# A change to a kernel

A Trainium2 kernel in raw Bass. Each change is traced through the code before it is run; then its result is given, and at the end why.

## The inputs

From the reference program:

~~~python
kernel_name = 'mk_decoder_preln_d1_seqx_r8_0eb1ec'
~~~

The reference program's inputs, by name, type and shape:

~~~text
x: float32 [32, 56, 128]
ctx_1024: float32 [32, 1500, 128]
L0_attn_W_ih: float32 [80, 128]
L0_attn_W_hh: float32 [80, 20]
L0_attn_b_ih: float32 [80]
L0_attn_b_hh: float32 [80]
L0_attn_W_mu: float32 [3, 20]
L0_attn_b_mu: float32 [3]
L0_attn_W_sig: float32 [1, 20]
L0_attn_b_sig: float32 [1]
L0_xattn_WQ: float32 [128, 1024]
L0_xattn_WK: float32 [128, 1024]
L0_xattn_WV: float32 [128, 1024]
L0_xattn_WO: float32 [1024, 128]
L0_xattn_bO: float32 [128]
L0_ffn_W_router: float32 [128, 4]
L0_ffn_W1: float32 [4, 128, 512]
L0_ffn_b1: float32 [4, 512]
L0_ffn_Wo: float32 [512, 128]
L0_ffn_bo: float32 [128]
L0_ffn_ln_gamma: float32 [128]
L0_ffn_ln_beta: float32 [128]
~~~

## The kernel

This version passes the check below. Parts that the changes do not touch are left out, as marked.

~~~python
from contextlib import ExitStack
import concourse.bass as bass
from concourse import mybir
F32 = mybir.dt.float32
F32R = mybir.dt.float32r
I32 = mybir.dt.int32
ALU = mybir.AluOpType
ACT = mybir.ActivationFunctionType
AX = mybir.AxisListType
def decoder_layer(nc, x, ctx_1024, W_ih, W_hh, b_ih, b_hh, W_mu, b_mu, W_sig, b_sig,
                  WQ, WK, WV, WO, bO, W_router, W1, b1, Wo, bo, ln_gamma, ln_beta, out):
    B, S, D = x.shape
    L = ctx_1024.shape[1]
    PE = W_hh.shape[1]
    NB = W_mu.shape[0]
    E, _, FF = W1.shape
    DK = 64
    H = WQ.shape[1] // DK
    TOK = 2 * S
    PAIRS = B // 2
    CH = 12
    CR = L // CH
    HQ = H * S
    HALF = HQ // 2
# ... lines 25 to 30 left out
    G4 = 4
    MB = FF // 128
    GROUPS = PAIRS // G4
# ... lines 34 to 40 stand in the diff
            return stack.enter_context(nc.sbuf_tensor(name, shape, dt))
        ps = stack.enter_context(nc.psum_tensor("ps", [128, 8, 512], F32))
        score_ps = [ps[0:CR, 2 * n:2 * n + 2, 0:HALF] for n in range(2)]
        usum_ps = ps[:, 4:6, 0:HALF]
        SIDE = 6
        resid = sb("resid", [TOK, PAIRS * D])
        resid_k = resid[:].rearrange("p (k d) -> p k d", k=PAIRS)
        xnorm = sb("xnorm", [TOK, PAIRS, D])
        xT = sb("xT", [D, PAIRS, TOK])
        ident = sb("ident", [128, 128])
        ones = sb("ones", [128, 128])
        ones_r = sb("ones_r", [128, 128], F32R)
        qk_w = sb("qk_w", [D, H, D])
        vo_w = sb("vo_w", [D, H, D])
        bO_row = sb("bO_row", [1, D])
# ... lines 56 to 62 stand in the diff
        veps = sb("veps", [TOK, PAIRS])
        rstd = sb("rstd", [TOK, PAIRS])
        minus_half = sb("minus_half", [TOK, PAIRS])
        ctx_raw = [sb(f"ctx_raw{n}", [128, CH * D]) for n in range(2)]
        ctx_in = [r[0:CR, :].rearrange("p (c d) -> p c d", c=CH) for r in ctx_raw]
        ctx_hi = [sb(f"ctx_hi{n}", [CR, CH, D], F32R) for n in range(2)]
        ctx_lo = [sb(f"ctx_lo{n}", [CR, CH, D], F32R) for n in range(2)]
        ctxT_hi = [sb(f"ctxT_hi{n}", [D, L], F32R) for n in range(2)]
        ctxT_lo = [sb(f"ctxT_lo{n}", [D, L], F32R) for n in range(2)]
        q_hi = [sb(f"q_hi{n}", [D, HQ], F32R) for n in range(2)]
        q_lo = [sb(f"q_lo{n}", [D, HQ], F32R) for n in range(2)]
        p_hi = [sb(f"p_hi{n}", [CR, 2, HALF], F32R) for n in range(3)]
        p_lo = [sb(f"p_lo{n}", [CR, 2, HALF], F32R) for n in range(3)]
        max_diag = sb("max_diag", [128, HQ], F32R)
# ... lines 77 to 84 left out
        at = [0]
        def cut(size, parts=128):
            at[0] += size
            assert at[0] <= ARENA
            return arena[0:parts, at[0] - size:at[0]]
# ... lines 90 to 94 left out
        at[0] = 0
# ... lines 96 to 124 left out
        rel = cut(TOK, TOK)
        causal = cut(TOK, TOK)
# ... lines 127 to 132 stand in the diff
        wq_raw = ctx_raw[1][:, 0:H * DK]
        wk_raw = w1_sb[:].rearrange("p e f -> p (e f)")[:, 0:H * DK]
# ... lines 135 to 153 stand in the diff
            "biased_cleared lstm_w_ps lstm_w_sb "
            "ln_step ln_var rstd_done ln_done xT_ps xT_sb ones_r_made "
# ... lines 156 to 158 left out
            "turned_w turned_w_sb folded folded_sb bits_set "
# ... lines 160 to 174 stand in the diff
        CP = 4
        PC = CH // CP
        def side_work(i, k):
# ... lines 178 to 191 stand in the diff
                        count[letter] += 1
            return rows
        def bank_read(what, which, i, k):
# ... lines 195 to 201 stand in the diff
            else:
# ... lines 203 to 211 left out
        def sequence(eng, period):
            for k in range(2):
                period(0, k)
            with eng.Fori(1, PAIRS - 1) as i:
                for k in range(2):
# ... lines 217 to 222 stand in the diff
        block = stack.enter_context(nc.Block())
        @block.sync
        def _(sp):
            sp.dma_start(resid_k, x.rearrange("b s d -> (b s) d").rearrange("(k p) d -> p k d", p=TOK)).then_inc(s["x_in"], 16)
            sp.dma_start(w_in[0:4 * PE, :], W_ih).then_inc(s["lstm_w_in"], 16)
            sp.dma_start(w_hh_in[0:4 * PE, :], W_hh).then_inc(s["lstm_w_in"], 16)
            sp.dma_start(w_head_in[0:NB, :], W_mu).then_inc(s["lstm_w_in"], 16)
            sp.dma_start(w_head_in[NB:NB + 1, :], W_sig).then_inc(s["lstm_w_in"], 16)
            need(sp, "biased_cleared", 2)
            sp.dma_start(headT[PE:PE + 1, 0:NB], b_mu.rearrange("(a n) -> a n", a=1)).then_inc(s["bias_in"], 16)
            sp.dma_start(headT[PE:PE + 1, NB:NB + 1], b_sig.rearrange("(a n) -> a n", a=1)).then_inc(s["bias_in"], 16)
            sp.dma_start(whhT[PE:PE + 1, :], b_ih.rearrange("(a n) -> a n", a=1)).then_inc(s["bias_in"], 16)
            sp.dma_start(whhT[PE + 1:PE + 2, :], b_hh.rearrange("(a n) -> a n", a=1)).then_inc(s["bias_in"], 16)
            sp.dma_start(wq_raw, WQ).then_inc(s["attn_w_in"], 16)
            sp.dma_start(wk_raw, WK).then_inc(s["attn_w_in"], 16)
            sp.dma_start(wv_raw, WV).then_inc(s["attn_w_in"], 16)
            sp.dma_start(wo_raw[:], WO.rearrange("(c p) n -> p c n", p=128)).then_inc(s["attn_w_in"], 16)
            sp.dma_start(bO_row[:], bO.rearrange("(a n) -> a n", a=1)).then_inc(s["attn_w_in"], 16)
            sp.dma_start(ctx_in[0], ctx_1024[0].rearrange("(p c) d -> p c d", p=CR)).then_inc(s["ctx_in0"], 16)
# ... lines 242 to 249 stand in the diff
            out_k = out.rearrange("b s d -> (b s) d").rearrange("(k p) d -> p k d", p=TOK)
            for g in range(GROUPS):
                need(sp, "out_made", g + 1)
                sp.dma_start(out_k[:, G4 * g:G4 * g + G4, :], o_sb[:, g % 2]).then_inc(s[f"out_stored{g % 2}"], 16)
            for n in range(2):
                sp.wait_ge(s[f"out_stored{n}"], 16 * (GROUPS // 2))
        @block.gpsimd
        def _(pool):
# ... lines 258 to 264 left out
            g.memset(ident[:], 0.0).then_inc(s["identity_made"], 1)
            pool.wait_ge(s["identity_made"], 1)
            g.affine_select(out=ident[:], in_=ident[:], compare_op=ALU.not_equal, fill=1.0, base=0,
# ... lines 268 to 280 stand in the diff
            g.memset(pos[:, 1:2], -float(S)).then_inc(s["rel_made"], 1)
            pool.wait_ge(s["rel_made"], 1)
            g.affine_select(out=pos[:, 1:2], in_=pos[:, 1:2], compare_op=ALU.is_ge, fill=0.0, base=-S,
                            pattern=[[0, 1]], channel_multiplier=1).then_inc(s["rel_made"], 1)
# ... lines 285 to 287 left out
            g.affine_select(out=causal_v, in_=causal_v, compare_op=ALU.is_ge, fill=0.0, base=0,
                            pattern=[[-S, 2], [-1, S]], channel_multiplier=1).then_inc(s["causal_made"], 1)
# ... lines 290 to 295 left out
            g.affine_select(out=pick_b, in_=pick_b, compare_op=ALU.is_ge, fill=0.0, base=0,
                            pattern=[[-PAIRS, 2], [0, S]], channel_multiplier=1).then_inc(s["picks_made"], 1)
            g.affine_select(out=pick_k, in_=pick_k, compare_op=ALU.not_equal, fill=1.0, base=0,
                            pattern=[[-1, PAIRS]], channel_multiplier=1).then_inc(s["picks_made"], 1)
            pool.wait_ge(s["picks_made"], 4)
            g.affine_select(out=pick_b, in_=pick_b, compare_op=ALU.is_ge, fill=0.0, base=PAIRS - 1,
# ... lines 302 to 307 stand in the diff
                need(pool, "weighted", CH * (nb - 1))
                g.tensor_tensor(ctx_hi[k][:, chunks, :], ctx_in[k][:, chunks, :], ones[0:CR, None, :].to_broadcast((CR, PC, D)), ALU.mult).then_inc(s["ctx_hi_done"], 1)
                need(pool, "ctx_hi_done", CP * nb + part + 1)
                g.tensor_tensor(ctx_lo[k][:, chunks, :], ctx_in[k][:, chunks, :], ctx_hi[k][:, chunks, :].bitcast(F32),
                                ALU.subtract).then_inc(s["ctx_lo_done"], 1)
            for part in range(CP):
                context_halves(0, 0, part)
            for q in range(GROUPS):
# ... lines 316 to 324 stand in the diff
                    need(pool, "prob_done", CH * b + j + 1)
                    summed = prob_sum[:, :, k, :]
                    chunk = [probs[n].rearrange("p a (h q) -> p (a h) q", h=HB) for n in range(3)]
                    if j == 1:
                        if k == 0:
                            need(pool, "sums_ps", 4 * i)
                        g.tensor_tensor(summed, chunk[0], chunk[1], ALU.add).then_inc(s["prob_added"], 1)
                    else:
                        need(pool, "prob_added", (CH - 1) * b + j - 1)
# ... lines 334 to 345 stand in the diff
            pe.wait_ge(s["identity_made"], 2)
# ... lines 347 to 349 left out
            tr(ps[0:PE, 3, 256:256 + NB + 1], w_head_in[0:NB + 1, :], ident[0:NB + 1, 0:NB + 1]).then_inc(s["lstm_w_ps"], 1)
            def turn_tokens(banks, count, q):
                pe.wait_ge(s["ln_done"], GROUPS * (count - 1) + q + 1)
                for t in range(G4):
                    m = tr(ps[:, banks[q], t * TOK:(t + 1) * TOK], xnorm[:, G4 * q + t, :], ident[0:TOK, 0:TOK])
                m.then_inc(s["xT_ps"], 1)
# ... lines 356 to 395 left out
            def fold(f):
                need(pe, "turned_w_sb", f + 1)
                need(pe, "folded_sb", 2 * f)
                for n in range(2):
                    part = slice(DK * n, DK * n + DK)
# ... lines 401 to 406 stand in the diff
                    if which == 0:
# ... lines 408 to 430 left out
                elif what == "project":
# ... lines 432 to 434 left out
                    for n in range(4):
# ... lines 436 to 441 stand in the diff
                               xT[:, bass.ds(i + 1, 1), :].rearrange("p k t -> p (k t)"), start=True, stop=True)
# ... lines 443 to 527 left out
            def period(i, k):
# ... lines 529 to 537 left out
                for j in range(CH):
# ... lines 539 to 544 left out
                    for half in range(2):
                        if j or not first:
                            weigh(*behind, half)
                        beside(j, 2 + half)
            sequence(pe, period)
            for half in range(2):
                weigh(B - 1, 1, CH - 1, half)
            for n in range(4):
                if n >= 2:
                    need(pe, "recip_done", 4 * (PAIRS - 1) + n - 1)
                side("sums", n, SIDE + n % 2, PAIRS, 0)
            for n in range(4):
                if n < 2:
                    need(pe, "recip_done", 4 * (PAIRS - 1) + n + 3)
# ... lines 559 to 607 stand in the diff
            ctx_pairs = ctx_1024.rearrange("(i n) (p c) d -> n p i (c d)", n=2, p=CR)
# ... lines 609 to 613 left out
            def copy_tokens(banks, count, q):
                need(act, "xT_ps", GROUPS * (count - 1) + q + 1)
                a(xT[:, G4 * q:G4 * q + G4, :].rearrange("d k t -> d (k t)"), ps[:, banks[q], 0:GT], ACT.Copy).then_inc(s["xT_sb"], 1)
            act.wait_ge(s["lstm_w_ps"], 1)
            need(act, "biased_cleared", 2)
# ... lines 619 to 624 stand in the diff
                copy_tokens(TOKEN_BANKS[0], 1, q)
# ... lines 626 to 720 left out
            def take_u(i, k):
                need(act, "weighted", CH * (2 * i + k))
# ... lines 723 to 728 stand in the diff
                last = isinstance(i, int) and i == PAIRS - 1 and k == 1
                for j in range(CH):
# ... lines 731 to 734 left out
                    a(probs[j % 3], score_ps[j % 2], ACT.Exp, scale=SCALE).then_inc(s["prob_done"], 1)
# ... lines 736 to 746 left out
                    for what, which, bank in slot_work(i, k, j):
                        if what == "turn":
                            turned_hi(i, k, which, bank)
                        elif what == "spread":
# ... lines 751 to 776 stand in the diff
        @block.vector
        def _(dve):
            v = nc.vector
            ln_steps = [0]
            def norm_step(m):
# ... lines 782 to 809 stand in the diff
            def then(m):
# ... lines 811 to 931 left out
            def add_heads(pair, which, bank):
# ... lines 933 to 936 left out
                for n in range(4):
# ... lines 938 to 945 left out
                    else:
                        m = v.scalar_tensor_tensor(tile, product, scale, tile, ALU.mult, ALU.add)
                    m.then_inc(s["head_added"], 1)
# ... lines 949 to 954 stand in the diff
                        turned_lo(i, k, which, bank)
                    elif what == "max":
                        read_max(i, k, which, bank)
                    elif what == "sums":
# ... lines 959 to 964 stand in the diff
            query_lo(-1, 1)
            need(dve, "bO_added", 1)
            def period(i, k):
                b = 2 * i + k
                first = isinstance(i, int) and i == 0 and k == 0
                last = isinstance(i, int) and i == PAIRS - 1 and k == 1
                for j in range(CH):
# ... lines 972 to 976 left out
                    if j in DVE_HI:
                        need(dve, "prob_done", c + 1)
                        v.tensor_copy(p_hi[j % 3][:], probs[j % 3]).then_inc(s["prob_hi_dve"], 1)
                        need(dve, "prob_hi_dve", len(DVE_HI) * b + DVE_HI.index(j) + 1)
                    else:
# ... lines 982 to 987 stand in the diff
            take_u(PAIRS, 0)
            for n in range(4):
# ... lines 990 to 1021 stand in the diff
                m.then_inc(s["y_step"], 1)
# ... lines 1023 to 1041 stand in the diff
                step(m)
# ... lines 1043 to 1054 stand in the diff
def kernel(**inputs):
    import numpy as _np
# ... lines 1057 to 1069 left out
~~~

## The check

Each version is built for the chip and then run in the instruction-level simulator with its race detector on. The run must end, and the outputs must be finite and agree with the reference within bounds. A version can fail by a data race, a semaphore race, a deadlock, NaN or inf, wrong values, a read of memory that it has not written, or a refusal by the build. The simulator fills memory that was never written with NaN and refuses most reads of bytes that still belong to an earlier tile.

## Change 1, to the kernel above

~~~diff
--- before.py
+++ after.py
@@ -34,7 +34,6 @@
     GT = G4 * TOK
     U8 = 2 * G4
     ITERS = S // U8
-    ONEHOT_STEPS = 5 + 2 * (E - 1) - 1
     assert CR * CH == L and RB * 128 == HQ and PAIRS % G4 == 0 and S % U8 == 0
     with ExitStack() as stack:
         def sb(name, shape, dt=F32):
@@ -56,7 +55,9 @@
         w1_sb = sb("w1_sb", [D, E, FF])
         b1_sb = sb("b1_sb", [E, FF])
         wo_sb = sb("wo_sb", [128, MB, D])
-        rows_sb = sb("rows_sb", [1, 3, D])
+        rows_sb = sb("rows_sb", [1, 2, D])
+        bo_sb = sb("bo_sb", [D, 1])
+        pick_e = sb("pick_e", [E, E, 128], F32R)
         wr_sb = sb("wr_sb", [D, E])
         stats = sb("stats", [TOK, PAIRS, 6])
         meanvar = sb("meanvar", [TOK, PAIRS, 2])
@@ -127,6 +128,7 @@
         i_idx = cut(TOK, TOK)
         pos = cut(4, TOK)
         wsum = cut(PAIRS, TOK)
+        pick_e_in = cut(E * 128, E).rearrange("p (e c) -> p e c", e=E)
         jp1_int = cut(S, B).bitcast(I32)
         idx_int = cut(TOK, TOK).bitcast(I32)
         p_int = cut(1, TOK).bitcast(I32)
@@ -135,19 +137,26 @@
         wv_raw = w1_sb[:].rearrange("p e f -> p (e f)")[:, H * DK:2 * H * DK]
         wT_sb = sb("wT_sb", [128, 2, 3, D])
         at[0] = 0
-        experts_in = cut(2 * E * D, TOK).rearrange("p (n e d) -> p n e d", n=2, e=E)
-        expertsT = [cut(E * GT).rearrange("p (e k t) -> p e k t", e=E, k=G4) for n in range(2)]
         inter = [cut(MB * GT).rearrange("p (m t) -> p m t", m=MB) for n in range(2)]
-        onehotT = cut(PAIRS * TOK, E)
+        at[0] = 9 * HQ
+        yT_sb = [cut(GT) for n in range(2)]
+        at[0] = 11 * HQ
         seen = cut(PAIRS, TOK)
         best = cut(PAIRS, TOK)
         logits = cut(PAIRS * E, TOK).rearrange("p (k e) -> p k e", e=E)
         is_best = cut(PAIRS * E, TOK).rearrange("p (k e) -> p k e", e=E)
         onehot = cut(PAIRS * E, TOK)
         onehot_k = onehot.rearrange("p (k e) -> p k e", e=E)
-        rows_b = cut(3 * D, TOK).rearrange("p (n d) -> p n d", n=3)
+        rows_b = cut(2 * D, TOK).rearrange("p (n d) -> p n d", n=2)
         y_sb = ctx_raw[0][0:TOK, 0:2 * G4 * D].rearrange("p (n k d) -> p n k d", n=2, k=G4)
         o_sb = ctx_raw[1][0:TOK, 0:2 * G4 * D].rearrange("p (n k d) -> p n k d", n=2, k=G4)
+        w1_hi = [ctxT_hi[e // 2][:, e % 2 * FF:(e % 2 + 1) * FF] for e in range(E)]
+        w1_lo = [ctxT_lo[e // 2][:, e % 2 * FF:(e % 2 + 1) * FF] for e in range(E)]
+        b1_r = ctx_hi[0][0:E, 0:8, :].rearrange("p c d -> p (c d)").rearrange("p (n f) -> p n f", n=2)
+        onehotT = [ctx_lo[0][0:E, :, :].rearrange("p c d -> p (c d)")[:, q * GT:(q + 1) * GT] for q in range(GROUPS - 1)] + [
+            ctx_hi[0][0:E, 8:CH, :].rearrange("p c d -> p (c d)")[:, 0:GT]]
+        xT_halves = max_diag[:].rearrange("p (n t) -> p n t", n=2)
+        expert_x = [t[:].rearrange("p (n t) -> p n t", n=2) for t in (*q_hi, *q_lo)]
         s = {name: stack.enter_context(nc.semaphore("s_" + name)) for name in (
             "x_in lstm_w_in bias_in attn_w_in ffn_w_in ctx_in0 ctx_in1 out_stored0 out_stored1 "
             "identity_made ones_made minus_made indices_made rel_made causal_made picks_made zeros_made "
@@ -160,15 +169,18 @@
             "ctx_hi_done ctx_lo_done ctxT_ps ctxT_hi_done ctxT_lo_done q_ps q_staged q_hi_done q_lo_done "
             "max_ps max_read max_found diag_done spread_ps neg_done seeded scored prob_done prob_hi_done prob_hi_dve "
             "prob_lo_done prob_added weighted u_act u_dve sums_ps recip_done projected head_added x2_done "
-            "rows_ps rows_copied logit_ps onehot_step onehotT_ps onehotT_sb masked expT_ps expT_sb hid_ps hid_act "
-            "y_ps y_added y_step y_var y_pow out_made"
+            "pick_e_made pick_e_sb rows_ps rows_copied logit_ps logits_read onehot_step onehot_made onehotT_ps onehotT_sb "
+            "w1_hi_done w1_lo_done b1_hi_done b1_lo_done xT_hi_done xT_lo_done mask_ps masked expert_used hid_ps hid_act "
+            "yT_ps yT_sb y_ps y_step y_var y_pow out_made"
         ).split()}
         def need(eng, name, value):
             if not isinstance(value, int) or value > 0:
                 eng.wait_ge(s[name], value)
         PLACES = ("mmmm ssms smpm m.pm m.pm m.pm mqmm mqmm mtmq t.dd q... t...",
                   "mmm. mm.m mm.m mm.. m.m. m.m. m.tm mm.. mmt. ..dd .... t...")
-        PIECES = {"m": "max", "d": "spread", "t": "turn", "s": "sums", "p": "project", "q": "query"}
+        LAST_POWERS = (1, 2, 4)
+        LAST_PLACES = ".... .... .... .x.. .... .x.l .x.. ...l ...l .... o.o. o..."
+        PIECES = {"x": "tokens", "l": "logits", "o": "onehot", "m": "max", "d": "spread", "t": "turn", "s": "sums", "p": "project", "q": "query"}
         DVE_HI = (9, 10, 11)
         def hi_count(b, j):
             return (CH - len(DVE_HI)) * b + sum(n not in DVE_HI for n in range(j + 1))
@@ -178,14 +190,13 @@
             first = isinstance(i, int) and i == 0
             last = isinstance(i, int) and i == PAIRS - 1
             skipped = ""
-            if last and k == 1:
-                skipped += "md"
+            words = LAST_PLACES if last and k == 1 else PLACES[k]
             if last:
                 skipped += "tq"
             if first:
                 skipped += "sp"
             rows, count = [], dict.fromkeys(PIECES, 0)
-            for slot, word in enumerate(PLACES[k].split()):
+            for slot, word in enumerate(words.split()):
                 for place, letter in enumerate(word):
                     if letter != "." and letter not in skipped:
                         rows.append(((slot, place), PIECES[letter], count[letter], SIDE + len(rows) % 2))
@@ -195,7 +206,9 @@
             nb = 2 * i + k + 1
             return {"turn": ("ctxT_lo_done", MP * (nb + 1) + which + 1), "max": ("max_read", RB * MP * nb + which + 1),
                     "spread": ("neg_done", 2 * nb + which + 1), "sums": ("recip_done", 4 * (i - 1) + which + 1),
-                    "project": ("head_added", H * (i - 1) + 4 * (which + 1)), "query": ("q_staged", 4 * (i + 1) + which + 1)}[what]
+                    "project": ("head_added", H * (i - 1) + 4 * (which + 1)), "query": ("q_staged", 4 * (i + 1) + which + 1),
+                    "tokens": ("xT_sb", 2 * GROUPS + which + 1), "logits": ("logits_read", which + 1),
+                    "onehot": ("onehotT_sb", which + 1)}[what]
         def side_banks(i, k):
             if isinstance(i, int) and i == 0 and k == 0:
                 before = {SIDE + 1: ("neg_done", 1), SIDE: ("neg_done", 2)}
@@ -217,6 +230,8 @@
                     period(i, k)
             for k in range(2):
                 period(PAIRS - 1, k)
+        Y_STEPS, Y_READ = 5, 3
+        YT_BANK, Y_BANK, ROWS_BANK = 4, 5, 5
         FOLD_BANK = 4
         SELF_BANK = (4, 5, 0, 1)
         TOKEN_BANKS = ((4, 5, 6, 7), (2, 3, 4, 5), (0, 1, 2, 3))
@@ -242,8 +257,9 @@
             sp.dma_start(b1_sb[:], b1).then_inc(s["ffn_w_in"], 16)
             sp.dma_start(wo_sb[:], Wo.rearrange("(m p) n -> p m n", p=128)).then_inc(s["ffn_w_in"], 16)
             sp.dma_start(wr_sb[:], W_router).then_inc(s["ffn_w_in"], 16)
-            for n, row in enumerate((bo, ln_gamma, ln_beta)):
+            for n, row in enumerate((ln_gamma, ln_beta)):
                 sp.dma_start(rows_sb[:, n, :], row.rearrange("(a n) -> a n", a=1)).then_inc(s["ffn_w_in"], 16)
+            sp.dma_start(bo_sb[:], bo.rearrange("(d a) -> d a", a=1)).then_inc(s["ffn_w_in"], 16)
             need(sp, "turned_w", H // 2)
             sp.dma_start(ctx_in[1], ctx_1024[1].rearrange("(p c) d -> p c d", p=CR)).then_inc(s["ctx_in1"], 16)
             sp.dma_start(w1_sb[:], W1.rearrange("e h i -> h e i")).then_inc(s["ffn_w_in"], 16)
@@ -268,13 +284,13 @@
                             pattern=[[-1, 128]], channel_multiplier=1).then_inc(s["identity_made"], 1)
             g.memset(ones[:], 1.0).then_inc(s["ones_made"], 1)
             g.memset(minus_half[:], -0.5).then_inc(s["minus_made"], 1)
-            def powers(count):
-                for q in range(GROUPS):
-                    tiles = slice(G4 * q, G4 * q + G4)
-                    pool.wait_ge(s["ln_var"], GROUPS * (count - 1) + q + 1)
-                    g.tensor_tensor(rstd[:, tiles], veps[:, tiles], minus_half[:, tiles], ALU.pow).then_inc(s["rstd_done"], 1)
+            def power(count, q):
+                tiles = slice(G4 * q, G4 * q + G4)
+                pool.wait_ge(s["ln_var"], GROUPS * (count - 1) + q + 1)
+                g.tensor_tensor(rstd[:, tiles], veps[:, tiles], minus_half[:, tiles], ALU.pow).then_inc(s["rstd_done"], 1)
             pool.wait_ge(s["minus_made"], 1)
-            powers(1)
+            for q in range(GROUPS):
+                power(1, q)
             g.iota(jp1_int, [[1, S]], base=1, channel_multiplier=0).then_inc(s["indices_made"], 1)
             g.iota(idx_int.rearrange("p (b i) -> p b i", b=2), [[0, 2], [1, S]], base=0, channel_multiplier=0).then_inc(s["indices_made"], 1)
             g.iota(p_int, [[0, 1]], base=1, channel_multiplier=1).then_inc(s["indices_made"], 1)
@@ -302,6 +318,10 @@
                             pattern=[[PAIRS, 2], [0, S]], channel_multiplier=-1).then_inc(s["picks_made"], 1)
             g.affine_select(out=pick_k, in_=pick_k, compare_op=ALU.not_equal, fill=1.0, base=-PAIRS,
                             pattern=[[-1, PAIRS]], channel_multiplier=1).then_inc(s["picks_made"], 1)
+            g.memset(pick_e_in, 0.0).then_inc(s["pick_e_made"], 1)
+            pool.wait_ge(s["pick_e_made"], 1)
+            g.affine_select(out=pick_e_in, in_=pick_e_in, compare_op=ALU.not_equal, fill=1.0, base=0,
+                            pattern=[[-1, E], [0, 128]], channel_multiplier=1).then_inc(s["pick_e_made"], 1)
             def context_halves(i, k, part):
                 nb, chunks = 2 * i + k, slice(PC * part, PC * part + PC)
                 need(pool, f"ctx_in{k}", 16 * (i + 1))
@@ -316,9 +336,15 @@
                 tiles = slice(G4 * q, G4 * q + G4)
                 pool.wait_ge(s["norm_in"], q + 1)
                 g.tensor_tensor(wsum[:, tiles], wsum[:, tiles], minus_half[:, tiles], ALU.pow).then_inc(s["norm_done"], 1)
-            powers(2)
+            for q in range(GROUPS):
+                power(2, q)
             need(pool, "ln_done", 2 * GROUPS)
             g.tensor_tensor(resid_k, resid_k, bO_b[:, None, :].to_broadcast((TOK, PAIRS, D)), ALU.add).then_inc(s["bO_added"], 1)
+            def expert_halves(e):
+                need(pool, "scored", CH * (B - 1 + e // 2))
+                g.tensor_tensor(w1_hi[e], w1_sb[:, e, :], ones[:, None, :].to_broadcast((128, MB, 128)), ALU.mult).then_inc(s["w1_hi_done"], 1)
+                need(pool, "w1_hi_done", e + 1)
+                g.tensor_tensor(w1_lo[e], w1_sb[:, e, :], w1_hi[e].bitcast(F32), ALU.subtract).then_inc(s["w1_lo_done"], 1)
             def period(i, k):
                 b = 2 * i + k
                 for j in range(1, CH):
@@ -334,12 +360,22 @@
                         g.tensor_tensor(summed, summed, chunk[j % 3], ALU.add).then_inc(s["prob_added"], 1)
                     if j % 2 == 0 and j // 2 <= CP and not (isinstance(i, int) and i == PAIRS - 1 and k == 1):
                         context_halves(i + k, 1 - k, j // 2 - 1)
+                    if isinstance(i, int) and i == PAIRS - 1 and k == 1:
+                        if j in LAST_POWERS:
+                            power(3, LAST_POWERS.index(j))
+                        elif j == 7:
+                            pool.wait_ge(s["ffn_w_in"], 16 * 7)
+                            expert_halves(0)
+                        elif j == 9:
+                            expert_halves(1)
             sequence(pool, period)
-            powers(3)
+            expert_halves(2)
+            expert_halves(3)
+            power(3, GROUPS - 1)
             for n in range(GROUPS):
+                tiles = slice(G4 * n, G4 * n + G4)
                 pool.wait_ge(s["y_var"], n + 1)
-                g.tensor_tensor(rstd[:, G4 * n:G4 * n + G4], veps[:, G4 * n:G4 * n + G4], minus_half[:, 0:G4],
-                                ALU.pow).then_inc(s["y_pow"], 1)
+                g.tensor_tensor(rstd[:, tiles], veps[:, tiles], minus_half[:, 0:G4], ALU.pow).then_inc(s["y_pow"], 1)
         @block.tensor
         def _(pe):
             mm, tr = nc.tensor.matmul, nc.tensor.transpose
@@ -401,6 +437,16 @@
                     mm(ps[:, FOLD_BANK + n, 0:D], wT_sb[part, f % 2, 0, :], wT_sb[part, f % 2, 1, :], start=True, stop=True)
                     m = mm(ps[:, FOLD_BANK + n, D:2 * D], wT_sb[part, f % 2, 2, :], wo_raw[part, f, :], start=True, stop=True)
                 m.then_inc(s["folded"], 1)
+            def router_logits(q, bank):
+                pe.wait_ge(s["xT_sb"], 2 * GROUPS + q + 1)
+                for t in range(G4):
+                    m = mm(ps[0:TOK, bank, t * E:(t + 1) * E], xT[:, G4 * q + t, :], wr_sb[:], start=True, stop=True)
+                m.then_inc(s["logit_ps"], 1)
+            def turn_onehot(q, bank):
+                pe.wait_ge(s["onehot_made"], GROUPS - 1 if q < GROUPS - 1 else GROUPS)
+                for t in range(G4):
+                    m = tr(ps[0:E, bank, t * TOK:(t + 1) * TOK], onehot[:, (G4 * q + t) * E:(G4 * q + t + 1) * E], ident[0:TOK, 0:TOK])
+                m.then_inc(s["onehotT_ps"], 1)
             def side(what, which, bank, i, k):
                 nk, nb = 1 - k, 2 * i + k + 1
                 if what == "turn":
@@ -436,6 +482,12 @@
                         h = 4 * which + n
                         m = mm(ps[0:TOK, bank, n * D:(n + 1) * D], u_sum[:, h].rearrange("p b q -> p (b q)"), vo_w[:, h, :], start=True, stop=True)
                     m.then_inc(s["projected"], 1)
+                elif what == "tokens":
+                    turn_tokens((bank,) * GROUPS, 3, which)
+                elif what == "logits":
+                    router_logits(which, bank)
+                elif what == "onehot":
+                    turn_onehot(which, bank)
                 elif what == "query":
                     for n in range(4):
                         m = mm(ps[:, bank, n * TOK:(n + 1) * TOK], qk_w[:, 4 * which + n, :],
@@ -559,49 +611,71 @@
                 else:
                     need(pe, "head_added", H * (PAIRS - 1) + 4 * (n - 1))
                 side("project", n, SIDE + n % 2, PAIRS, 0)
-            pe.wait_ge(s["ffn_w_in"], 16 * 7)
-            mm(ps[0:TOK, 5, 0:3 * D], ones[0:1, 0:TOK], rows_sb[:].rearrange("p n d -> p (n d)"), start=True, stop=True).then_inc(s["rows_ps"], 1)
-            for q in range(GROUPS):
-                turn_tokens(TOKEN_BANKS[2], 3, q)
-            for t in range(PAIRS):
-                if t % G4 == 0:
-                    pe.wait_ge(s["xT_sb"], 8 + t // G4 + 1)
-                m = mm(ps[0:TOK, 4, t * E:(t + 1) * E], xT[:, t, :], wr_sb[:], start=True, stop=True)
-            m.then_inc(s["logit_ps"], 1)
-            pe.wait_ge(s["onehot_step"], ONEHOT_STEPS)
-            for q in range(GROUPS):
+            mm(ps[0:TOK, ROWS_BANK, 0:2 * D], ones[0:1, 0:TOK], rows_sb[:].rearrange("p n d -> p (n d)"), start=True, stop=True).then_inc(s["rows_ps"], 1)
+            def spread_mask(n, e):
+                u = E * n + e
+                if u < 2:
+                    need(pe, "head_added", H * (PAIRS - 1) + 4 * (3 + u))
+                need(pe, "masked", u - 1)
+                if e == 0:
+                    pe.wait_ge(s["onehotT_sb"], max(n + 1, GROUPS - 1))
+                mm(ps[:, SIDE + e % 2, 0:GT], pick_e[:, e, :], onehotT[n], start=True, stop=True).then_inc(s["mask_ps"], 1)
+            def hidden(n, e):
+                need(pe, "masked", E * n + e + 1)
+                if n == 0:
+                    need(pe, "w1_lo_done", e + 1)
+                for m_ in range(MB):
+                    cols, o_ps = slice(m_ * 128, (m_ + 1) * 128), ps[:, m_, 0:GT]
+                    if e == 0:
+                        need(pe, "hid_act", MB * (n - 1) + m_ + 1)
+                        for half in range(2):
+                            mm(o_ps, b1_r[:, half, cols], onehotT[n], start=(half == 0), stop=False)
+                    for w, x_half in ((w1_hi[e], 0), (w1_lo[e], 0), (w1_hi[e], 1)):
+                        last = e == E - 1 and x_half == 1
+                        m = mm(o_ps, w[:, cols], expert_x[e][:, x_half, :], start=False, stop=last)
+                    if e == E - 1:
+                        m.then_inc(s["hid_ps"], 1)
+                    elif m_ == MB - 1:
+                        m.then_inc(s["expert_used"], 1)
+            def output(n):
+                need(pe, "yT_sb", n)
+                for m_ in range(MB):
+                    need(pe, "hid_act", MB * n + m_ + 1)
+                    m = mm(ps[:, YT_BANK, 0:GT], wo_sb[:, m_, :], inter[n % 2][:, m_, :], start=(m_ == 0), stop=(m_ == MB - 1))
+                m.then_inc(s["yT_ps"], 1)
+            def turn_output(n):
+                need(pe, "yT_sb", n + 1)
+                if n:
+                    need(pe, "y_step", Y_STEPS * (n - 1) + Y_READ)
                 for t in range(G4):
-                    m = tr(ps[0:E, q, t * TOK:(t + 1) * TOK], onehot[:, (G4 * q + t) * E:(G4 * q + t + 1) * E], ident[0:TOK, 0:TOK])
-                m.then_inc(s["onehotT_ps"], 1)
-            def turn_experts(n):
-                for t in range(G4):
-                    tile = G4 * n + t
-                    need(pe, "masked", tile + 1)
-                    need(pe, "expT_sb", tile - 1)
-                    for e in range(E):
-                        m = tr(ps[:, SIDE + t % 2, e * TOK:(e + 1) * TOK], experts_in[:, t % 2, e, :], ident[0:TOK, 0:TOK])
-                    m.then_inc(s["expT_ps"], 1)
-            turn_experts(0)
-            pe.wait_ge(s["onehotT_sb"], GROUPS)
+                    m = tr(ps[0:TOK, Y_BANK, t * D:(t + 1) * D], yT_sb[n % 2][:, t * TOK:(t + 1) * TOK], ident[:])
+                m.then_inc(s["y_ps"], 1)
+            pe.wait_ge(s["b1_lo_done"], 1)
+            spread_mask(0, 0)
+            spread_mask(0, 1)
             for n in range(GROUPS):
-                if n + 1 < GROUPS:
-                    turn_experts(n + 1)
-                need(pe, "expT_sb", G4 * (n + 1))
-                for m_ in range(MB):
-                    need(pe, "hid_act", MB * (n - 1) + m_ + 1)
-                    o_ps, cols = ps[:, m_, 0:GT], slice(m_ * 128, (m_ + 1) * 128)
-                    mm(o_ps, b1_sb[:, cols], onehotT[:, n * GT:(n + 1) * GT], start=True, stop=False)
-                    for e in range(E):
-                        m = mm(o_ps, w1_sb[:, e, cols], expertsT[n % 2][:, e].rearrange("p k t -> p (k t)"), start=False, stop=(e == E - 1))
-                    m.then_inc(s["hid_ps"], 1)
-                need(pe, "y_added", n - 1)
-                for t in range(G4):
-                    for m_ in range(MB):
-                        if t == 0:
-                            need(pe, "hid_act", MB * n + m_ + 1)
-                        m = mm(ps[0:TOK, 4 + n % 2, t * D:(t + 1) * D], inter[n % 2][:, m_, t * TOK:(t + 1) * TOK], wo_sb[:, m_, :],
-                               start=(m_ == 0), stop=(m_ == MB - 1))
-                m.then_inc(s["y_ps"], 1)
+                for e in range(E):
+                    hidden(n, e)
+                    u = E * n + e + 2
+                    if u < E * GROUPS:
+                        spread_mask(u // E, u % E)
+                    if n == 0 and e == 2:
+                        turn_tokens((YT_BANK,) * GROUPS, 3, GROUPS - 1)
+                    if n == 1 and e == 0:
+                        pe.wait_ge(s["rows_copied"], 1)
+                        router_logits(GROUPS - 1, ROWS_BANK)
+                    if n == 1 and e == 2:
+                        turn_onehot(GROUPS - 1, YT_BANK)
+                if n == 1:
+                    pe.wait_ge(s["onehotT_sb"], GROUPS)
+                    pe.wait_ge(s["logits_read"], GROUPS)
+                    output(0)
+                elif n > 1:
+                    turn_output(n - 2)
+                    output(n - 1)
+            turn_output(GROUPS - 2)
+            output(GROUPS - 1)
+            turn_output(GROUPS - 1)
         @block.scalar
         def _(act):
             a = nc.scalar.activation
@@ -619,6 +693,8 @@
             a(wihT, ps[:, 3, 0:4 * PE], ACT.Copy).then_inc(s["lstm_w_sb"], 1)
             a(whhT[0:PE, :], ps[0:PE, 3, 128:128 + 4 * PE], ACT.Copy).then_inc(s["lstm_w_sb"], 1)
             a(headT[0:PE, :], ps[0:PE, 3, 256:256 + NB + 1], ACT.Copy).then_inc(s["lstm_w_sb"], 1)
+            act.wait_ge(s["pick_e_made"], 2)
+            a(pick_e[:], pick_e_in, ACT.Copy).then_inc(s["pick_e_sb"], 1)
             act.wait_ge(s["ones_made"], 1)
             a(ones_r[:], ones[:], ACT.Copy).then_inc(s["ones_r_made"], 1)
             for q in range(GROUPS):
@@ -723,6 +799,9 @@
                 if k == 1:
                     need(act, "projected", 4 * i)
                 a(u_sum[:, 0:HB, 1 - k, :], usum_ps[:, 0, :].rearrange("p (h q) -> p h q", h=HB), ACT.Copy).then_inc(s["u_act"], 1)
+            def copy_onehot(q, bank):
+                need(act, "onehotT_ps", q + 1)
+                a(onehotT[q], ps[0:E, bank, 0:GT], ACT.Copy).then_inc(s["onehotT_sb"], 1)
             def period(i, k):
                 b = 2 * i + k
                 first = isinstance(i, int) and i == 0 and k == 0
@@ -751,26 +830,31 @@
                             negate_max(i, k, which, bank)
                         elif what == "query":
                             stage_query(i, which, bank)
+                        elif what == "tokens":
+                            copy_tokens((bank,) * GROUPS, 3, which)
+                        elif what == "onehot":
+                            copy_onehot(which, bank)
+                    if last and j == 6:
+                        act.wait_ge(s["ffn_w_in"], 16 * 7)
+                        need(act, "weighted", CH * (B - 1))
+                        a(b1_r[:, 0, :], b1_sb[:], ACT.Copy).then_inc(s["b1_hi_done"], 1)
                     if j == CH - 1 and not (isinstance(i, int) and i == PAIRS - 1):
                         query_hi(i, k)
             sequence(act, period)
             take_u(PAIRS, 0)
-            for q in range(GROUPS):
-                copy_tokens(TOKEN_BANKS[2], 3, q)
-            for q in range(GROUPS):
-                need(act, "onehotT_ps", q + 1)
-                a(onehotT[:, q * GT:(q + 1) * GT], ps[0:E, q, 0:GT], ACT.Copy).then_inc(s["onehotT_sb"], 1)
-            def copy_experts(n):
-                need(act, "hid_ps", MB * (n - 1))
-                for t in range(G4):
-                    need(act, "expT_ps", G4 * n + t + 1)
-                    a(expertsT[n % 2][:, :, t, :], ps[:, SIDE + t % 2, 0:E * TOK].rearrange("p (e t) -> p e t", e=E),
-                      ACT.Copy).then_inc(s["expT_sb"], 1)
-            copy_experts(0)
+            def group_halves(n):
+                need(act, "masked", E * n)
+                a(xT_halves[:, 0, :], xT[:, G4 * n:G4 * n + G4, :].rearrange("d k t -> d (k t)"), ACT.Copy).then_inc(s["xT_hi_done"], 1)
+            act.wait_ge(s["spread_ps"], 2 * B)
+            group_halves(0)
             for n in range(GROUPS):
+                if n == 0:
+                    copy_tokens((YT_BANK,) * GROUPS, 3, GROUPS - 1)
                 if n + 1 < GROUPS:
-                    copy_experts(n + 1)
-                need(act, "y_ps", n - 1)
+                    group_halves(n + 1)
+                if n == 1:
+                    copy_onehot(GROUPS - 1, YT_BANK)
+                need(act, "yT_ps", n - 1)
                 for m_ in range(MB):
                     need(act, "hid_ps", MB * n + m_ + 1)
                     a(inter[n % 2][:, m_, :], ps[:, m_, 0:GT], ACT.Gelu).then_inc(s["hid_act"], 1)
@@ -782,28 +866,28 @@
                 ln_steps[0] += 1
                 m.then_inc(s["ln_step"], 1)
                 dve.wait_ge(s["ln_step"], ln_steps[0])
+            def moments(count, q):
+                group = range(G4 * q, G4 * q + G4)
+                for t in group:
+                    m = v.bn_stats(stats[:, t, :], resid_k[:, t, :])
+                norm_step(m)
+                for t in group:
+                    m = v.bn_aggr(meanvar[:, t, :], stats[:, t, :])
+                norm_step(m)
+                v.tensor_scalar(veps[:, G4 * q:G4 * q + G4], meanvar[:, G4 * q:G4 * q + G4, 1], 1e-5, None, ALU.add).then_inc(s["ln_var"], 1)
+            def scale(count, q):
+                dve.wait_ge(s["rstd_done"], GROUPS * (count - 1) + q + 1)
+                for t in range(G4 * q, G4 * q + G4):
+                    m = v.tensor_scalar(xnorm[:, t, :], resid_k[:, t, :], meanvar[:, t, 0:1], rstd[:, t:t + 1], ALU.subtract, ALU.mult)
+                m.then_inc(s["ln_done"], 1)
             def layer_norm(count, before=None):
-                def moments(q):
+                for q in range(GROUPS):
                     if before:
                         before(q)
-                    group = range(G4 * q, G4 * q + G4)
-                    for t in group:
-                        m = v.bn_stats(stats[:, t, :], resid_k[:, t, :])
-                    norm_step(m)
-                    for t in group:
-                        m = v.bn_aggr(meanvar[:, t, :], stats[:, t, :])
-                    norm_step(m)
-                    v.tensor_scalar(veps[:, G4 * q:G4 * q + G4], meanvar[:, G4 * q:G4 * q + G4, 1], 1e-5, None, ALU.add).then_inc(s["ln_var"], 1)
-                def scale(q):
-                    dve.wait_ge(s["rstd_done"], GROUPS * (count - 1) + q + 1)
-                    for t in range(G4 * q, G4 * q + G4):
-                        m = v.tensor_scalar(xnorm[:, t, :], resid_k[:, t, :], meanvar[:, t, 0:1], rstd[:, t:t + 1], ALU.subtract, ALU.mult)
-                    m.then_inc(s["ln_done"], 1)
-                moments(0)
-                for q in range(1, GROUPS):
-                    moments(q)
-                    scale(q - 1)
-                scale(GROUPS - 1)
+                    moments(count, q)
+                    if q:
+                        scale(count, q - 1)
+                scale(count, GROUPS - 1)
             dve.wait_ge(s["x_in"], 16)
             layer_norm(1)
             gauss_count = [0]
@@ -949,6 +1033,39 @@
                 if which == 3:
                     need(dve, "head_added", H * (pair + 1))
                     v.tensor_tensor(tile, tile, odd_heads[:], ALU.add).then_inc(s["x2_done"], 1)
+            route_count = [0]
+            def route(m):
+                route_count[0] += 1
+                m.then_inc(s["onehot_step"], 1)
+                dve.wait_ge(s["onehot_step"], route_count[0])
+            def choose_experts(lo, hi):
+                x, k = slice(lo, hi), hi - lo
+                dve.wait_ge(s["logits_read"], hi // G4)
+                route(v.tensor_reduce(best[:, x], logits[:, x, :], AX.X, ALU.max))
+                route(v.tensor_tensor(is_best[:, x, :], logits[:, x, :], best[:, x, None].to_broadcast((TOK, k, E)), ALU.is_equal))
+                v.tensor_copy(seen[:, x], is_best[:, x, 0])
+                route(v.tensor_copy(onehot_k[:, x, 0], is_best[:, x, 0]))
+                for e in range(1, E):
+                    m = v.scalar_tensor_tensor(onehot_k[:, x, e], seen[:, x], 0.5, is_best[:, x, e], ALU.is_lt, ALU.mult)
+                    if e + 1 < E:
+                        route(m)
+                        route(v.tensor_tensor(seen[:, x], seen[:, x], is_best[:, x, e], ALU.max))
+                m.then_inc(s["onehot_made"], hi // G4 - lo // G4)
+            def read_logits(q, bank):
+                dve.wait_ge(s["logit_ps"], q + 1)
+                v.tensor_copy(logits[:, G4 * q:G4 * q + G4, :].rearrange("p k e -> p (k e)"), ps[0:TOK, bank, 0:G4 * E]).then_inc(s["logits_read"], 1)
+            def beside_last_batch(j):
+                if j in (0, 1, 3):
+                    if j == 0:
+                        need(dve, "x2_done", PAIRS - 1)
+                    moments(3, (0, 1, 3).index(j))
+                elif j in (2, 4, 5):
+                    scale(3, (2, 4, 5).index(j))
+                elif j == 7:
+                    dve.wait_ge(s["b1_hi_done"], 1)
+                    v.tensor_tensor(b1_r[:, 1, :], b1_sb[:], b1_r[:, 0, :].bitcast(F32), ALU.subtract).then_inc(s["b1_lo_done"], 1)
+                elif j == 9:
+                    choose_experts(0, G4 * (GROUPS - 1))
             def side_reads(i, k, j, places):
                 for what, which, bank in slot_work(i, k, j, places):
                     if what == "turn":
@@ -959,6 +1076,8 @@
                         invert_sums(i - 1, which, bank)
                     elif what == "project":
                         add_heads(i - 1, which, bank)
+                    elif what == "logits":
+                        read_logits(which, bank)
             query_lo(-1, 0)
             for n in range(RB * MP):
                 read_max(-1, 1, n, SIDE + n % 2)
@@ -982,6 +1101,8 @@
                         need(dve, "prob_hi_done", hi_count(b, j))
                     v.tensor_tensor(p_lo[j % 3][:], probs[j % 3], p_hi[j % 3][:].bitcast(F32), ALU.subtract).then_inc(s["prob_lo_done"], 1)
                     side_reads(i, k, j, (2, 3))
+                    if last:
+                        beside_last_batch(j)
                     if j == CH - 1 and not (isinstance(i, int) and i == PAIRS - 1):
                         query_lo(i, k)
             sequence(dve, period)
@@ -990,32 +1111,20 @@
                 invert_sums(PAIRS - 1, n, SIDE + n % 2)
             for n in range(4):
                 add_heads(PAIRS - 1, n, SIDE + n % 2)
-            need(dve, "x2_done", PAIRS)
-            dve.wait_ge(s["rows_ps"], 1)
-            v.tensor_copy(rows_b.rearrange("p n d -> p (n d)"), ps[0:TOK, 5, 0:3 * D]).then_inc(s["rows_copied"], 1)
-            layer_norm(3)
-            route_count = [0]
-            def route(m):
-                route_count[0] += 1
-                m.then_inc(s["onehot_step"], 1)
-                dve.wait_ge(s["onehot_step"], route_count[0])
-            dve.wait_ge(s["logit_ps"], 1)
-            route(v.tensor_copy(logits.rearrange("p k e -> p (k e)"), ps[0:TOK, 4, 0:PAIRS * E]))
-            route(v.tensor_reduce(best, logits, AX.X, ALU.max))
-            route(v.tensor_tensor(is_best, logits, best[:, :, None].to_broadcast((TOK, PAIRS, E)), ALU.is_equal))
-            route(v.tensor_copy(seen, is_best[:, :, 0]))
-            route(v.tensor_copy(onehot_k[:, :, 0], is_best[:, :, 0]))
-            for e in range(1, E):
-                route(v.scalar_tensor_tensor(onehot_k[:, :, e], seen, 0.5, is_best[:, :, e], ALU.is_lt, ALU.mult))
-                if e + 1 < E:
-                    route(v.tensor_tensor(seen, seen, is_best[:, :, e], ALU.max))
-            assert route_count[0] == ONEHOT_STEPS
-            def mask_experts(n):
-                for t in range(G4):
-                    tile = G4 * n + t
-                    need(dve, "expT_ps", tile - 1)
-                    v.tensor_tensor(experts_in[:, t % 2], xnorm[:, tile, None, :].to_broadcast((TOK, E, D)),
-                                    onehot_k[:, tile, :, None].to_broadcast((TOK, E, D)), ALU.mult).then_inc(s["masked"], 1)
+            def low_tokens(n):
+                dve.wait_ge(s["xT_hi_done"], n + 1)
+                v.tensor_tensor(xT_halves[:, 1, :], xT[:, G4 * n:G4 * n + G4, :].rearrange("d k t -> d (k t)"),
+                                xT_halves[:, 0, :].bitcast(F32), ALU.subtract).then_inc(s["xT_lo_done"], 1)
+                dve.wait_ge(s["xT_lo_done"], n + 1)
+            def mask_tokens(n, e):
+                if e == 0:
+                    low_tokens(n)
+                dve.wait_ge(s["mask_ps"], E * n + e + 1)
+                if n and e < E - 1:
+                    dve.wait_ge(s["expert_used"], (E - 1) * (n - 1) + e + 1)
+                elif n:
+                    dve.wait_ge(s["hid_ps"], MB * n)
+                v.tensor_tensor(expert_x[e], xT_halves.bitcast(F32), ps[:, SIDE + e % 2, None, 0:GT].to_broadcast((128, 2, GT)), ALU.mult).then_inc(s["masked"], 1)
             y_count = [0]
             def step(m):
                 y_count[0] += 1
@@ -1023,19 +1132,17 @@
                 dve.wait_ge(s["y_step"], y_count[0])
             def over_t(n):
                 return rows_b[:, n, None, :].to_broadcast((TOK, G4, D))
-            dve.wait_ge(s["rows_copied"], 1)
-            mask_experts(0)
-            for n in range(GROUPS):
-                if n + 1 < GROUPS:
-                    mask_experts(n + 1)
+            def take_output(n):
+                dve.wait_ge(s["yT_ps"], n + 1)
+                need(dve, "y_ps", n - 1)
+                v.scalar_tensor_tensor(yT_sb[n % 2], ps[:, YT_BANK, 0:GT], bo_sb[:, 0:1], xT[:, G4 * n:G4 * n + G4, :].rearrange("d k t -> d (k t)"),
+                                       ALU.add, ALU.add).then_inc(s["yT_sb"], 1)
+            def finish(n):
                 tiles = slice(G4 * n, G4 * n + G4)
-                y, o = y_sb[:, n % 2], o_sb[:, n % 2]
-                need(dve, "y_ps", n + 1)
-                v.tensor_tensor(y, ps[0:TOK, 4 + n % 2, :].rearrange("p (k d) -> p k d", k=G4), xnorm[:, tiles, :], ALU.add).then_inc(s["y_added"], 1)
-                dve.wait_ge(s["y_added"], n + 1)
-                step(v.tensor_tensor(y, y, over_t(0), ALU.add))
+                y, o, y_ps = y_sb[:, n % 2], o_sb[:, n % 2], ps[0:TOK, Y_BANK, :].rearrange("p (k d) -> p k d", k=G4)
+                dve.wait_ge(s["y_ps"], n + 1)
                 for t in range(G4):
-                    m = v.bn_stats(stats[:, t, :], y[:, t, :])
+                    m = v.bn_stats(stats[:, t, :], y_ps[:, t, :])
                 step(m)
                 for t in range(G4):
                     m = v.bn_aggr(meanvar[:, t, :], stats[:, t, :])
@@ -1043,12 +1150,38 @@
                 v.tensor_scalar(veps[:, tiles], meanvar[:, 0:G4, 1], 1e-12, None, ALU.add).then_inc(s["y_var"], 1)
                 dve.wait_ge(s["y_pow"], n + 1)
                 for t in range(G4):
-                    m = v.tensor_scalar(y[:, t, :], y[:, t, :], meanvar[:, t, 0:1], rstd[:, G4 * n + t:G4 * n + t + 1], ALU.subtract, ALU.mult)
+                    m = v.tensor_scalar(y[:, t, :], y_ps[:, t, :], meanvar[:, t, 0:1], rstd[:, G4 * n + t:G4 * n + t + 1], ALU.subtract, ALU.mult)
                 step(m)
-                step(v.tensor_tensor(y, y, over_t(1), ALU.mult))
-                step(v.tensor_tensor(y, y, over_t(2), ALU.add))
+                assert y_count[0] == Y_STEPS * n + Y_READ
+                step(v.tensor_tensor(y, y, over_t(0), ALU.mult))
+                step(v.tensor_tensor(y, y, over_t(1), ALU.add))
+                assert y_count[0] == Y_STEPS * (n + 1)
                 need(dve, f"out_stored{n % 2}", 16 * (n // 2))
                 v.tensor_tensor(o, y, resid_k[:, tiles, :], ALU.add).then_inc(s["out_made"], 1)
+            dve.wait_ge(s["rows_ps"], 1)
+            v.tensor_copy(rows_b.rearrange("p n d -> p (n d)"), ps[0:TOK, ROWS_BANK, 0:2 * D]).then_inc(s["rows_copied"], 1)
+            dve.wait_ge(s["rows_copied"], 1)
+            mask_tokens(0, 0)
+            mask_tokens(0, 1)
+            need(dve, "x2_done", PAIRS)
+            moments(3, GROUPS - 1)
+            mask_tokens(0, 2)
+            scale(3, GROUPS - 1)
+            mask_tokens(0, 3)
+            mask_tokens(1, 0)
+            mask_tokens(1, 1)
+            read_logits(GROUPS - 1, ROWS_BANK)
+            choose_experts(G4 * (GROUPS - 1), PAIRS)
+            mask_tokens(1, 2)
+            mask_tokens(1, 3)
+            for n in range(2, GROUPS + 2):
+                if n < GROUPS:
+                    mask_tokens(n, 0)
+                take_output(n - 2)
+                if n < GROUPS:
+                    for e in range(1, E):
+                        mask_tokens(n, e)
+                finish(n - 2)
 _INS = ["x", "ctx_1024", "L0_attn_W_ih", "L0_attn_W_hh", "L0_attn_b_ih", "L0_attn_b_hh", "L0_attn_W_mu", "L0_attn_b_mu",
         "L0_attn_W_sig", "L0_attn_b_sig", "L0_xattn_WQ", "L0_xattn_WK", "L0_xattn_WV", "L0_xattn_WO", "L0_xattn_bO",
         "L0_ffn_W_router", "L0_ffn_W1", "L0_ffn_b1", "L0_ffn_Wo", "L0_ffn_bo", "L0_ffn_ln_gamma", "L0_ffn_ln_beta"]
~~~

### Trace

1. Hunks in order.
- ONEHOT_STEPS goes.
- rows_sb shrinks to two rows; bo_sb, pick_e and pick_e_in are added.
- The arena is recut: inter at 0, yT_sb at 9*HQ, seen to rows_b from 11*HQ.
- New aliases: w1_hi/w1_lo on ctxT_hi/ctxT_lo, b1_r on ctx_hi[0], onehotT on ctx_lo[0] and ctx_hi[0], xT_halves on max_diag, expert_x on q_hi/q_lo.
- The semaphore list changes; LAST_PLACES and its bank_read entries are added.
- SP loads bo_sb.
- Pool gets power, pick_e_in and expert_halves.
- PE gets router_logits and turn_onehot in the last period, and a new FFN tail. Its `pe.wait_ge(s["ffn_w_in"], 16 * 7)` goes.
- ACT gets the pick_e copy, token and one-hot copies, b1 high half and group_halves.
- DVE gets moments/scale in the last batch, choose_experts, mask_tokens, take_output and finish.

2. Sizes. `8 + t // G4 + 1` in the old code against 2 * GROUPS gives GROUPS = 4, so PAIRS = 16 and B = 32. Four projects of four heads give H = 16, so HQ = 16*S and GT = 8*S = HQ/2. xT_halves as two parts of GT fills max_diag exactly, and each expert_x fills one q tile. inter takes 2*4*GT = 4*HQ, below 9*HQ; yT_sb ends at 10*HQ, below 11*HQ. b1_r takes 8*128 = 1024 = 2*FF with FF = 512. onehotT needs 3*GT, at most 1536 with one bank per group. These fit.

3. Is w1_hi written too early? expert_halves(0) and (1) wait `scored` for CH*(B-1), which ends batch 30, the last reader of ctxT_hi[0]. Experts 2 and 3 wait CH*B. Both pairs are guarded, and w1_lo waits for w1_hi_done.
The operands are [128, 512] for output and weights and [128, 4, 128] for ones. The element counts match, as the hardware needs; whether the builder wants identical shapes is not shown, and it remains a small doubt.

4. Do b1_r and onehotT overwrite live context halves? ACT at j = 6 of the last period waits `weighted` for CH*(B-1), so batch 30 has finished with ctx_hi[0] and ctx_lo[0]. Pool makes no further halves for k = 0 there. The onehot copies of groups 0 to 2 come at slots 10 and 11 on the same ACT queue, and the fourth comes later on it, in the tail. Closed.

5. Is max_diag free for group_halves(0)? Spread pieces give two increments per batch, 64 in all, and ACT waits `2 * B`. The last period has no spread. Later groups wait masked E*n. Closed.

6. Tail progress. PE issues masks 0 and 1, and each hidden(n, e) issues mask u = 4n+e+2. DVE mask(1,0) waits mask_ps 5 and expert_used 1; PE has given mask_ps 5 after hidden(0,2). mask(1,3) waits hid_ps 4, given in hidden(0,3). For group 3's tokens, PE turn_tokens at n = 0, e = 2 waits ln_done 12, and DVE scales after mask(0,2), which hidden(0,2) already needed. The one-hot of group 3: logits at (1,0), read after mask(1,1), turned at (1,2); DVE needs nothing later than mask_ps 6 before that, given after hidden(0,3). ACT has copied tokens and waits only for masked 4 before the Gelus of n = 0. For n = 3, mask(3,0) precedes take_output(1); PE runs output(1) at the end of n = 2, after issuing masks 12 and 13. No cycle appears.

7. PSUM at the tail. Banks 0 to 3 hold the hidden sums, each opened by the b1 matmul with start. Bank 4 alternates tokens, one-hot and yT, with xT_sb, onehotT_sb and yT_sb between users; output(0) waits for onehotT_sb 4. Bank 5 takes rows, then logits after rows_copied, then y after logits_read 4 and y_step 3. Masks on banks 6 and 7 wait masked u-1. No conflict appears.

8. Removed wait. The old PE stream held `pe.wait_ge(s["ffn_w_in"], 16 * 7)` before the rows matmul and all router matmuls. Which lines now order PE's read of wr_sb with `sp.dma_start(wr_sb[:], W_router).then_inc(s["ffn_w_in"], 16)`? The seven DMAs on that semaphore are b1, Wo, W_router, two rows, bo and W1, 112 in all.
router_logits has only `pe.wait_ge(s["xT_sb"], 2 * GROUPS + q + 1)` and then reads `wr_sb[:]`. xT_sb 9 comes from ACT copying tokens that descend from resid, which carries nothing about W_router.

9. Can another engine's wait cover it? The printed waits for 112 are Pool at j = 7 and ACT in the last period at j == 6. LAST_PLACES by slot: 3 is ".x..", 5 is ".x.l", 6 is ".x..", 7 and 8 are "...l". The first "l" stands at slot 5, place 3, so PE issues router_logits(0) in slot 5. ACT issues its wait only after its slot 6 work, and Pool's is later still. An edge from ACT's wait can reach PE only through ACT increments after j = 6, so the matmuls in slots 7 and 8 may be covered, but those of slot 5 are not.

10. Does the DMA queue give the order? ctx_in1 was issued on SP after wr_sb and its completion reaches PE through Pool. The Trainium skill page on DMA bandwidth and descriptors says completion is not FIFO per issuing engine: a later DMA's full count says nothing about an earlier one on engines that the later does not use, and ctx_in1 with 125 partitions uses 5 engines where wr_sb with 128 uses 16. So ctx_in1 does not cover W_router. In time the load lands long before the last batch, so values would be right, yet no semaphore orders the pair. Left-out lines could hold another ffn_w_in wait, but none is printed, and the old PE wait stood just before the first use.

11. Other reads that lost that wait: the rows matmul and wo_sb come after PE has consumed ACT results made later than j = 6, and w1_hi, b1_r and bo_sb follow the Pool or ACT waits. pick_e_sb is never waited on, but ACT made pick_e long before its later increments that PE waits for. These close.

12. Weighing. The tail's counts and alias guards hold. The shape doubt in step 3 rests on unseen builder behaviour. The slot 5 router matmul reads wr_sb with no ordering after its DMA on any schedule, which a race detector is expected to report as a data race, unless it treats one DMA queue as ordered.

Verdict before the run: it fails with a data race (chance of passing: 30 in 100).

### Result

The version failed with a data race.

~~~text
RaceCondition: Single-core race (core 0)
READ(wr_sb) without proper synchronization with prior op WRITE(wr_sb) that updates s_ffn_w_in to 48, but this READ only waited on s_ffn_w_in >= 0. The prior op is SDMA packets on HWDGE queue of SP (qSPDynamicHW) engines 0,1,2,3,4,5,6,7,8,9,10,11,12,13,14,15 (#17 on engine 0).
Prior Instruction I-70 :  SP DMACopy out=[dt.float32@wr_sb_set:[[4, 128], [1, 4]]] in=[dt.float32@in_L0_ffn_W_router_dram_set:[[4, 128], [1, 4]]] queue=qSPDynamicHW mode=Copy oob_is_err=True cce_op=AluOpType.bypass single_packet=False ant_dge_precooked=True  update:S[s_ffn_w_in]+=16
Current Instruction I-2859 :  PE Matmult wait:S[s_xT_sb]>=9 out=[dt.float32@ps_set+3072:[[4096, 112], [1, 4]]] in=[dt.float32@wr_sb_set:[[4, 128], [1, 4]], dt.float32@xT_set:[[1792, 128], [1, 112]]] start_tensor_calc=True stop_tensor_calc=True tile_size=(128, 128) tile_position=(0, 0) 
~~~

## Trying a fix

Steps 8 and 9 found this fault: I-70 is the W_router DMA that raises s_ffn_w_in to 48, and I-2859 is the first matmul of router_logits(0), waiting only for s_xT_sb >= 9. PE is to wait for the full 112, since the semaphore's seven DMAs finish in any order.

~~~diff
--- before.py
+++ after.py
@@ -439,4 +439,5 @@
                 m.then_inc(s["folded"], 1)
             def router_logits(q, bank):
+                pe.wait_ge(s["ffn_w_in"], 16 * 7)
                 pe.wait_ge(s["xT_sb"], 2 * GROUPS + q + 1)
                 for t in range(G4):
~~~

The wait stands before every read of wr_sb and covers all seven loads, so the rows and wo_sb matmuls that follow on PE are ordered too. Deadlock is unlikely: the last load, W1, waits only for turned_w, which PE raises during setup. The main risk is a second race hidden behind this one, in the recut arena or the tail, where some lines are left out. Chance of passing: 76 in 100.

The patched version failed with a data race.

~~~text
PsumBankConflict: PSUM bank conflict (core 0): PE WRITE(ps) and the earlier Activation READ(ps) both use PSUM bank 6, partitions 0-31, and nothing orders them: the earlier instruction is Activation instruction #1602 and engine PE is only synchronized with Activation instructions through #1601. Two engines may not access one 2048-byte PSUM bank within the same 32-partition quadrant at the same time, reads included and whether or not their bytes overlap (here partitions 0-3 on Activation and 0-111 on PE): the bank is one single-ported RAM per partition and the hardware does not arbitrate. On trn2 the NEFF runs to completion and NRT reports TRAINIUM_NC_ERROR_TYPE_PSUM_COLLISION (NRT_EXEC_COMPLETED_WITH_ERR, code 1004), a colliding read can return corrupted data and a colliding Activation or DVE write is mostly dropped; measured for every pairing of a PE write, an Activation read or write and a DVE read or write in one block, clean across quadrants and across banks. Order the two with a semaphore wait, or put them on different banks. (neuron-cc's scheduler fences such pairs, in a pass co
~~~

### A second try, on top of the first

The first fault is gone; one it hid shows. The message, cut at its end, has PE write bank 6, partitions 0-111, after an unordered ACT read of partitions 0-3. Nine pieces of LAST_PLACES alternate from SIDE, so row 8, onehot 2 in slot 11, uses bank 6; copy_onehot reads its E = 4 partitions. The drain's first side("sums", 0, SIDE, PAIRS, 0) reuses bank 6, likely writing 112 token rows. In the printed lines there only n >= 2 waits, for recip_done. The wait for the last probabilities likely reaches ACT #1601, the Exp just before copy #1602. The added final o set this off. PE must wait for onehotT_sb at GROUPS - 1 before the drain's sums; that also covers onehot 1 on bank 7. Later masks wait for head_added, so no other printed place needs it.

~~~diff
--- before.py
+++ after.py
@@ -603,4 +603,5 @@
             for half in range(2):
                 weigh(B - 1, 1, CH - 1, half)
+            need(pe, "onehotT_sb", GROUPS - 1)
             for n in range(4):
                 if n >= 2:
~~~

The third copy's increment follows its PSUM read, so both side banks are free of one-hot reads before the sums start. PE has issued all three transposes by then, and the fourth can only follow this wait, so neither deadlock nor a semaphore race is expected. The printed tail guards banks 4 and 5 by their own counts. What remains is a further hidden fault in the recut arena or in left-out lines. Chance of passing: 77 in 100.

The patched version passed the check.

The passing run bears out both hand-overs together; neither hunk was run to the end alone, and the patched version was not run on a chip. Both cure by true ordering. The second try guessed at left-out lines of `side` and of the last weighing. PE gives up starting the drain's sums beside ACT's third one-hot copy. The first forecast's "waits only for turned_w" is false: W1's load also stands behind `need(sp, "biased_cleared", 2)`.

## Why change 1 failed

The deciding rule comes from the first message: a read needs proper synchronization with the load that wrote its bytes, here a wait that covers the load's increment. The passing kernel had it in PE's `pe.wait_ge(s["ffn_w_in"], 16 * 7)`, ahead of the rows and router matmuls, which the change dropped as it moved the router matmuls of groups 0 to 2 into the last period.

The second rule is stated by the second message and by the Trainium skill's PSUM page: two engines must not access one bank within one 32-partition quadrant at the same time, reads included, even on different bytes. Before the change the one-hots were turned after the drain, into banks 0 to 3, so no one-hot copy could meet the drain's sums on the side banks.

Harm on a chip from the first fault is unclear and was not run. The Trainium skill's DMA page says only the full semaphore increment shows that data has landed, yet this load is issued about 31 batches before its read.

The trace in hindsight. Steps 8 and 9 decided the first fault, and the recount agrees. Step 10 rightly rejects `ctx_in1` as cover, and the result settles that doubt. The build's acceptance settles the shape doubt of step 3.

Step 7 is false in "No conflict appears". It skips the hand-over of bank 6 from the last one-hot turn to the tail sums, which the second run reported. Bank 7 was likely covered already: ACT's slot 10 copy precedes its slot 11 Exp, whose result the last weighing needs, while the slot 11 copy out of bank 6 follows that Exp. Part of `side` and the weighing's waits are left out. The patched version's `need(pe, "onehotT_sb", GROUPS - 1)` before the sums closes the hand-over on both banks.

To carry over. When a change removes one engine's wait on a load semaphore or moves readers earlier, list every buffer loaded under that semaphore and find, for the first read of each on that engine, a wait that covers its load, on that engine itself or through another engine's wait whose later increment it has waited for. When it adds work on shared PSUM banks, follow each bank to its next writer too, past the end of the loop.
